# A change to a kernel

A Trainium2 kernel in raw Bass. Each change is traced through the code before it is run; then its result is given, and at the end why.

## The inputs

From the reference program:

~~~python
kernel_name = 'mk_xattn_seq_d1_seqx_r2_d8e81a'
~~~

The reference program's inputs, by name, type and shape:

~~~text
x: float32 [32, 512, 512]
ctx_1024: float32 [32, 77, 512]
mask_BxS2_ik0: int32 [32, 77]
L0_xattn_edge_fea: float32 [1]
L0_xattn_wq: float32 [512, 512]
L0_xattn_bq: float32 [512]
L0_xattn_wk: float32 [512, 512]
L0_xattn_bk: float32 [512]
L0_xattn_wv: float32 [512, 512]
L0_xattn_bv: float32 [512]
L0_xattn_gamma: float32 [512]
L0_xattn_beta: float32 [512]
~~~

## The kernel

This version passes the check below. Parts that the changes do not touch are left out, as marked.

~~~python
from contextlib import ExitStack
import concourse.bass as bass
from concourse import mybir
F32 = mybir.dt.float32
F32R = mybir.dt.float32r
I32 = mybir.dt.int32
ALU = mybir.AluOpType
ACT = mybir.ActivationFunctionType
AX = mybir.AxisListType
P = 128
HEADS = 16
PAD = float(-2**32 + 1)
LN_EPS = 1e-5
BANK = 512
DMA = 16
def at_least(eng, sem, value):
    if isinstance(value, int) and value <= 0:
        return
    eng.wait_ge(sem, value)
def xattn(nc, x, xT, ctxT, mask, wqT, bq, wkT, bk, wvT, bv, gamma, beta, out):
    B, T, D = x.shape
    S = mask.shape[2]
    DH = D // HEADS
    KC = D // P
    NG = D // P
    HG = HEADS // NG
    TT = T // P
    HH = HEADS // 2
    ROWS = HH * S
    NT = -(-ROWS // P)
    VW = DH + 1
    SCALE = float(DH) ** -0.5
    GS = HG * (S + 1)
    CB = 8
    KDMA = 3 * HG * DMA
    QDMA = 3 * DMA
    CR = CB * S
    CHUNKS = B // CB
    HB = CB // 2
    HR = HB * S
    KS = 5
    SW = S + 1
    QW = 3 * DH
    assert HG == 4
    VT = -(-CR // P)
    v_n = [min(P, CR - P * j) for j in range(VT)]
    assert HR <= BANK and D == 512 and T == 512 and B % CB == 0
    tile_rows = [min(P, ROWS - P * i) for i in range(NT)]
# ... lines 49 to 51 left out
    VCOLS = max(tile_cols)
# ... lines 53 to 57 left out
    k_dram = nc.dram_tensor("k_scratch", (B, P, 2, NG, S), F32, kind="Internal").ap()
    v_dram = nc.dram_tensor("v_scratch", (B * S, HEADS * VW), F32, kind="Internal").ap()
    v_rows = v_dram.rearrange("(b s) (h w) -> b s h w", s=S, w=VW)
    with ExitStack() as whole:
        def sb(where, name, shape, dt):
            return where.enter_context(nc.sbuf_tensor(name, shape, dt))
        def ps(where, name, shape):
            return where.enter_context(nc.psum_tensor(name, shape, F32))
        def sem(name):
            return whole.enter_context(nc.semaphore(name))
# ... lines 68 to 70 left out
        ident = sb(whole, "ident", [P, P], F32)
        xT_raw = sb(whole, "xT_raw", [P, KC, T], F32)
# ... lines 73 to 86 left out
        x_lo_ready = sem("x_lo_ready")
# ... lines 88 to 152 left out
            def keep_of(m):
                return keep[:, m, :, :].rearrange("p i s -> p (i s)").unsqueeze(1).broadcast_to([P, HB // 2, 2 * S])
# ... lines 155 to 179 left out
                def load_keys(b):
                    if b == 0:
                        sp.wait_ge(bd_zeroed, 2)
                    for ac in range(2):
                        for h in range(3):
                            rows = slice(DH * h, DH * h + DH)
                            sp.dma_start(k_ac0[rows, ac, :, h, 0:S].bitcast(F32), k_dram[b, rows, 0, :, :]
                                         ).then_inc(k_loaded[0], DMA)
                        rows = slice(DH * ac, DH * ac + DH)
                        sp.dma_start(k_ac0[QW:P, ac, :, ac, 0:S].bitcast(F32), k_dram[b, rows, 1, :, :]
                                     ).then_inc(k_loaded[0], DMA)
                    for q in range(2):
                        sp.dma_start(k_b0[DH * q:DH * q + DH, :, 1, 0:S].bitcast(F32), k_dram[b, QW:P, 0, :, :]
                                     ).then_inc(k_loaded[0], DMA)
                        rows = slice(DH * (q + 2), DH * (q + 2) + DH)
                        sp.dma_start(k_b0[rows, :, q, 0:S].bitcast(F32), k_dram[b, rows, 1, :, :]
                                     ).then_inc(k_loaded[0], DMA)
# ... lines 197 to 532 left out
        x_loaded = sem("x_loaded")
        scale_loaded = sem("scale_loaded")
        out_stored = [sem(f"out_stored_{i}") for i in range(2)]
# ... lines 536 to 539 left out
        exp_done = sem("exp_done")
        turned = sem("turned")
        pt_ready = sem("pt_ready")
        pv_done = sem("pv_done")
        inv_ready = sem("inv_ready")
        attn_ready = sem("attn_ready")
        resid_done = sem("resid_done")
        stats_done = sem("stats_done")
        meanvar_done = sem("meanvar_done")
        var_ready = sem("var_ready")
        half_set = sem("half_set")
        rstd_ready = sem("rstd_ready")
        shift_ready = sem("shift_ready")
        normed = sem("normed")
        scaled = sem("scaled")
        out_ready = sem("out_ready")
        row_scaled = sem("row_scaled")
        row_ready = sem("row_ready")
        last_scaled = sem("last_scaled")
        last_ready = sem("last_ready")
        with ExitStack() as two:
            x_hi = [x_hi0, sb(two, "x_hi1", [P, KC, T], F32R)]
            x_lo = [x_lo0, sb(two, "x_lo1", [P, KC, T], F32R)]
            k_ac = [k_ac0, sb(two, "k_ac1", [P, 2, NG, 3, SW], F32R)]
# ... lines 564 to 569 left out
            x_rows = sb(two, "x_rows", [P, TT, D], F32)
            gamma_all = sb(two, "gamma_all", [P, D], F32)
            beta_all = sb(two, "beta_all", [P, D], F32)
# ... lines 573 to 575 left out
            meanvar = sb(two, "meanvar", [P, TT, 2], F32)
            var_eps = sb(two, "var_eps", [P, TT], F32)
            neg_mean = sb(two, "neg_mean", [P, TT], F32)
            minus_half = sb(two, "minus_half", [P, TT], F32)
            rstd = sb(two, "rstd", [P, TT], F32)
            shift = sb(two, "shift", [P, TT], F32)
            s_ps = [ps(two, f"s_ps{i}", [P, 2, BANK]) for i in range(2)]
            t_ps = ps(two, "t_ps", [P, BANK])
            q_ps = [ps(two, f"q_ps{i}", [P, BANK]) for i in range(2)]
            o_ps = ps(two, "o_ps", [P, BANK])
            X_STEPS = (2, 3, 4, 6)
            def real(b):
                return not isinstance(b, int) or 0 <= b < B
            TURNS_AHEAD = ([], [], [2], [])
            TURNS_BEHIND = ([0], [1], [3], [4])
            def is_last(b):
                return isinstance(b, int) and b == B - 1
            def is_dve_row(b, t):
                return isinstance(b, int) and (b, t) == (B - 3, TT - 1)
            def v_buffer(b, h):
                return 2 if is_last(b) and h == 1 else h
            def pool_rows(b, t):
                return b * 4 + (t + 1) - (1 if isinstance(b, int) and b > B - 3 else 0)
            def bank_of(b, t):
                return q_ps[0] if is_last(b) and t % 2 == 0 else o_ps
            def q_bank(b, g):
                return q_ps[g % 2]
            def q_of_step(s):
                half, u = (s + 2) // 4, (s + 2) % 4
                return (half + 1) // 2, (0 if half == 1 else 2) + u // 2, u % 2
            def in_phase_one(b, g=0):
                return isinstance(b, int) and b == 0 and g < 2
            def steps(eng, body):
                for a in range(-1, 4):
                    body(a, a % 2)
                with eng.Fori(2, B // 2 - 1) as pair:
                    body(pair * 2, 0)
                    body(pair * 2 + 1, 1)
                for a in range(B - 2, B + 3):
                    body(a, a % 2)
            block = two.enter_context(nc.Block())
            @block.sync
            def _(sp):
                def load_v(b, h):
                    if v_buffer(b, h) < 2:
                        at_least(sp, pv_done, b * 8 + (4 * h - 4))
                    if isinstance(b, int) and b == 0:
                        sp.wait_ge(zeros_set, 5)
                    for i, row, hd, key, n in pieces:
                        col = (hd - first_head[i]) * VW
                        sp.dma_start(v_tiles[v_buffer(b, h)][row:row + n, i, col:col + VW],
                                     v_rows[b, key:key + n, HH * h + hd, :]).then_inc(v_loaded[v_buffer(b, h)], DMA)
                def store(b, t, par):
                    if is_last(b):
                        sp.wait_ge(last_ready, t + 1)
                    elif is_dve_row(b, t):
                        sp.wait_ge(row_ready, 1)
                    else:
                        sp.wait_ge(out_ready, pool_rows(b, t))
                    sp.dma_start(out[b, P * t:P * t + P, :], y[par][:, t, :]).then_inc(out_stored[par], DMA)
                def load_keys(b, par):
                    at_least(sp, scores_done, b * 8 - 8)
# ... lines 638 to 647 left out
                    for q in range(2):
# ... lines 649 to 651 left out
                        sp.dma_start(k_b[par][rows, :, q, 0:S].bitcast(F32), k_dram[b, rows, 1, :, :]
                                     ).then_inc(k_loaded[par], DMA)
                sp.dma_start(gamma_all[:], gamma.partition_broadcast(P)).then_inc(scale_loaded, DMA)
                sp.dma_start(beta_all[:], beta.partition_broadcast(P)).then_inc(scale_loaded, DMA)
                def step(a, par):
                    if real(a + 2) and not in_phase_one(a + 1):
                        at_least(sp, x_hi_ready, a * 4 + 8)
                        at_least(sp, x_lo_ready, a * 4 + 8)
                        for k in range(KC):
                            sp.dma_start(xT_raw[:, k, :], xT[a + 2, P * k:P * k + P, :]).then_inc(xT_loaded[k], DMA)
                    if real(a - 1) and not is_last(a - 1):
                        load_v(a - 1, 1)
                    if real(a - 1):
                        at_least(sp, resid_done, a * 4 - 4)
                        sp.dma_start(x_rows[:], x[a - 1].rearrange("(t p) d -> p t d", p=P)
                                     ).then_inc(x_loaded, DMA)
                    if real(a + 1) and not in_phase_one(a + 1):
                        load_keys(a + 1, 1 - par)
                    if real(a - 3):
                        store(a - 3, 1, 1 - par)
                        store(a - 3, 2, 1 - par)
                        store(a - 3, 3, 1 - par)
                    if real(a):
                        load_v(a, 0)
                    if is_last(a):
                        load_v(a, 1)
                    if real(a - 2):
                        store(a - 2, 0, par)
                steps(sp, step)
                for par in range(2):
                    sp.wait_ge(out_stored[par], DMA * TT * B // 2)
            @block.tensor
            def _(pe):
                terms = [(0, 1), (1, 0), (0, 0)]
                def q_half(b, g, part, par, turn_between):
                    if part == 0:
                        pe.wait_ge(x_hi_ready, b * 4 + 4)
                        pe.wait_ge(x_lo_ready, b * 4 + 4)
                        at_least(pe, q_hi_ready, b * 8 + (2 * g - 2))
                        at_least(pe, q_lo_ready, b * 8 + (2 * g - 2))
# ... lines 692 to 702 left out
                def scores(b, h, t, par):
# ... lines 704 to 708 left out
                    for j in range(2):
# ... lines 710 to 714 left out
                        mm = pe.matmul(s_ps[t % 2][:, j, 2 * SW:GS], q_b[:, g, P * t:P * t + P],
                                       k_b[par][:, g, :, :].rearrange("p h s -> p (h s)"),
                                       start=False, stop=True, skip_group_check=True)
                    mm.then_inc(scores_done, 1)
                def turn(b, h, i):
                    pe.wait_ge(exp_done, b * 8 + (4 * h + 4))
                    at_least(pe, pt_ready, b * (2 * NT) + (NT * h + i))
                    w = tile_rows[i]
                    for t in range(TT):
                        mm = pe.transpose(t_ps[0:w, P * t:P * t + P],
                                          probs[h][:, t, P * i:P * i + w], ident[:, :])
                    mm.then_inc(turned, 1)
                def product(b, h, t):
                    pe.wait_ge(pt_ready, b * (2 * NT) + (NT * h + NT))
                    if v_buffer(b, h) == 2:
                        pe.wait_ge(v_loaded[2], DMA * len(pieces))
                    else:
                        pe.wait_ge(v_loaded[h], (b + 1) * (DMA * len(pieces)))
                    at_least(pe, attn_ready, b * 8 + (4 * h + t) - (1 if is_last(b) else 0))
                    for i in range(NT):
                        w, col = tile_rows[i], first_head[i] * VW
                        mm = pe.matmul(bank_of(b, t)[:, col:col + tile_cols[i]], pt[h][0:w, i, P * t:P * t + P],
                                       v_tiles[v_buffer(b, h)][0:w, i, 0:tile_cols[i]], start=(i == 0),
                                       stop=(i == NT - 1), skip_group_check=True)
                    mm.then_inc(pv_done, 1)
                def step(a, par):
                    for s in range(8):
                        h, t = s // 4, s % 4
                        ahead, g, part = q_of_step(s)
                        between = [(a - 1 + h, 1 - h, i) for i in TURNS_AHEAD[t]] if real(a - 1 + h) else []
                        if real(a + ahead) and not in_phase_one(a + ahead, g):
                            q_half(a + ahead, g, part, (par + ahead) % 2, between)
                            between = []
                        last_turns = is_last(a - 1) and h == 0
                        if last_turns:
                            product(a - 1, h, t)
                        for i in between:
                            turn(*i)
                        if real(a):
                            scores(a, h, t, par)
                        if real(a - 1 + h):
                            for i in TURNS_BEHIND[t]:
                                turn(a - 1 + h, 1 - h, i)
                        if real(a - 1) and not last_turns:
                            product(a - 1, h, t)
                steps(pe, step)
            @block.vector
            def _(dve):
                def o_heads(b, t):
                    return bank_of(b, t)[:, 0:HH * VW].rearrange("p (h w) -> p h w", w=VW)
                def invert_sums(b, h, t):
                    u = 4 * h + t
                    dve.wait_ge(pv_done, b * 8 + (u + 1))
                    dve.reciprocal(inv_sum[:, u, :], o_heads(b, t)[:, :, DH]).then_inc(inv_ready, 1)
                def scale_attn(b, h, t, par):
                    u = 4 * h + t
                    dve.wait_ge(inv_ready, b * 8 + (u + 1))
                    if h == 0:
                        if isinstance(b, int) and is_dve_row(b - 2, t):
                            dve.wait_ge(row_scaled, 1)
                        else:
                            at_least(dve, scaled, b * 4 + (t - 7))
                    dve.tensor_tensor(attn[par][:, t, HH * DH * h:HH * DH * (h + 1)].rearrange(
                                          "p (h w) -> p h w", w=DH),
                                      o_heads(b, t)[:, :, 0:DH],
                                      inv_sum[:, u, :].unsqueeze(2).broadcast_to([P, HH, DH]),
                                      ALU.mult).then_inc(attn_ready, 1)
                def row_stats(b, t, par):
                    dve.wait_ge(resid_done, b * 4 + (t + 1))
                    dve.bn_stats(stats[:, t, :], attn[par][:, t, :]).then_inc(stats_done, 1)
                def mean_and_var(b, t):
                    dve.bn_aggr(meanvar[:, t, :], stats[:, t, :]).then_inc(meanvar_done, 1)
                def row_factors(b):
                    dve.wait_ge(meanvar_done, b * 4 + 4)
                    at_least(dve, normed, b * 4)
                    dve.tensor_scalar(var_eps[:], meanvar[:, :, 1], LN_EPS, None, ALU.add
                                      ).then_inc(var_ready, 1)
                    dve.tensor_scalar(neg_mean[:], meanvar[:, :, 0], -1.0, None, ALU.mult
                                      ).then_inc(var_ready, 1)
                def scale_row(b, t, par):
                    dve.wait_ge(normed, b * 4 + (t + 1))
                    dve.wait_ge(out_stored[par], DMA * TT * (b // 2))
                    dve.tensor_tensor(y[par][:, t, :], attn[par][:, t, :], gamma_all[:], ALU.mult
                                      ).then_inc(row_scaled, 1)
                    dve.wait_ge(row_scaled, 1)
                    dve.tensor_tensor(y[par][:, t, :], y[par][:, t, :], beta_all[:], ALU.add
                                      ).then_inc(row_ready, 1)
                def add_row(b, t, par):
                    dve.wait_ge(attn_ready, b * 8 + (5 + t))
                    dve.wait_ge(x_loaded, b * DMA + DMA)
                    dve.tensor_tensor(attn[par][:, t, :], attn[par][:, t, :], x_rows[:, t, :], ALU.add
                                      ).then_inc(resid_done, 1)
                def finish_output(par):
                    dve.wait_ge(var_ready, B * 2)
                    dve.wait_ge(out_stored[par], DMA * TT * ((B - 1) // 2))
                    for t in range(TT):
                        dve.scalar_tensor_tensor(out=y[par][:, t, :], in0=attn[par][:, t, :],
                                                 scalar=neg_mean[:, t:t + 1], in1=gamma_all[:],
                                                 op0=ALU.add, op1=ALU.mult).then_inc(last_scaled, 1)
                    dve.wait_ge(rstd_ready, B)
                    for t in range(TT):
                        dve.wait_ge(last_scaled, t + 1)
                        dve.scalar_tensor_tensor(out=y[par][:, t, :], in0=y[par][:, t, :],
                                                 scalar=rstd[:, t:t + 1], in1=beta_all[:],
                                                 op0=ALU.mult, op1=ALU.add).then_inc(last_ready, 1)
                def q_low(b, g):
                    dve.wait_ge(q_hi_ready, b * 8 + (2 * g + 2))
                    dve.scalar_tensor_tensor(out=q_c[0:QW, g, :], in0=q_bank(b, g)[0:QW, :], scalar=bq_col[0:QW, g:g + 1],
                                             in1=q_a[0:QW, g, :], op0=ALU.add, op1=ALU.subtract
                                             ).then_inc(q_lo_ready, 1)
                    dve.scalar_tensor_tensor(out=q_b[DH:2 * DH, g, :], in0=q_bank(b, g)[QW:P, :],
                                             scalar=bq_col[QW:P, g:g + 1], in1=q_b[QW:P, g, :],
                                             op0=ALU.add, op1=ALU.subtract).then_inc(q_lo_ready, 1)
                def score_heads(t):
                    return s_ps[t % 2][:, :, 0:GS].rearrange("p j (h s) -> p j h s", s=SW)[:, :, :, 0:S]
# ... lines 830 to 834 left out
                def subtract_max(b, h, t):
                    u = 4 * h + t
                    dve.wait_ge(max_ready, b * 8 + (u + 1))
                    if t == 0:
                        at_least(dve, turned, b * (2 * NT) + (NT * h - NT))
                    dve.tensor_tensor(probs[h][:, t, :].rearrange("p (j h s) -> p j h s", j=2, s=S), score_heads(t),
                                      row_max[:, u, :].rearrange("p (j h) -> p j h", j=2).unsqueeze(3).broadcast_to(
                                          [P, 2, HG, S]), ALU.subtract).then_inc(shifted, 1)
                def step(a, par):
                    for s in range(8):
                        h, t = s // 4, s % 4
                        last = None
                        if s == 0 and real(a - 2):
                            last = (a - 2, 1, 3)
                        if s > 0 and real(a - 1):
                            last = (a - 1, (s - 1) // 4, (s - 1) % 4)
                        if last is not None:
                            invert_sums(*last)
                        ending = (is_last(a - 1) and s >= 6) or (is_last(a - 2) and s == 0)
                        t_end = (s - 6) % 8
                        if ending:
                            add_row(B - 1, t_end, (B - 1) % 2)
                        if last is not None:
                            scale_attn(*last, par if s == 0 else 1 - par)
                        if s % 2 == 0:
                            ahead, g, part = q_of_step((s - 1) % 8)
                            behind = a - 1 if s == 0 else a
                            if real(behind + ahead) and not in_phase_one(behind + ahead, g):
                                q_low(behind + ahead, g)
                        if ending:
                            row_stats(B - 1, t_end, (B - 1) % 2)
                            if s == 0:
                                add_row(B - 1, TT - 1, (B - 1) % 2)
                            dve.wait_ge(stats_done, (B - 1) * 4 + (t_end + 1))
                            mean_and_var(B - 1, t_end)
                            if s == 0:
                                row_stats(B - 1, TT - 1, (B - 1) % 2)
                                dve.wait_ge(stats_done, B * 4)
                                mean_and_var(B - 1, TT - 1)
                                row_factors(B - 1)
                                finish_output((B - 1) % 2)
                        if is_last(a - 1) and s == 0:
                            scale_row(B - 3, TT - 1, 1 - par)
                        rows = None
                        if real(a - 2) and s < 2 and not is_last(a - 2):
                            rows = (a - 2, 2 + s)
                            row_stats(*rows, par)
                        if real(a - 1) and s >= 6 and not is_last(a - 1):
                            rows = (a - 1, s - 6)
                            row_stats(*rows, 1 - par)
                        if rows is not None:
                            dve.wait_ge(stats_done, rows[0] * 4 + (rows[1] + 1))
                        if real(a):
                            maximum(a, h, t)
                        if rows is not None:
                            mean_and_var(*rows)
                        if real(a):
                            subtract_max(a, h, t)
                        if s == 1 and real(a - 2) and not is_last(a - 2):
                            row_factors(a - 2)
                dve.wait_ge(scale_loaded, 2 * DMA)
                steps(dve, step)
            @block.gpsimd
            def _(pool):
                def add_rows(b, t, par):
                    pool.wait_ge(attn_ready, b * 8 + (5 + t))
                    pool.wait_ge(x_loaded, b * DMA + DMA)
                    pool.tensor_tensor(attn[par][:, t, :], attn[par][:, t, :], x_rows[:, t, :], ALU.add
                                       ).then_inc(resid_done, 1)
                def scale_rows(b, t, par):
                    pool.wait_ge(normed, b * 4 + (t + 1))
                    if t == 0:
                        at_least(pool, out_stored[par], b * (DMA * TT // 2) - par * (DMA * TT // 2))
                    pool.tensor_tensor(y[par][:, t, :], attn[par][:, t, :], gamma_all[:], ALU.mult
                                       ).then_inc(scaled, 1)
                    pool.wait_ge(scaled, pool_rows(b, t))
                    pool.tensor_tensor(y[par][:, t, :], y[par][:, t, :], beta_all[:], ALU.add).then_inc(out_ready, 1)
                def row_factors(b):
                    pool.wait_ge(var_ready, b * 2 + 2)
                    pool.tensor_tensor(rstd[:], var_eps[:], minus_half[:], ALU.pow).then_inc(rstd_ready, 1)
                    pool.wait_ge(rstd_ready, b + 1)
                    pool.tensor_tensor(shift[:], neg_mean[:], rstd[:], ALU.mult).then_inc(shift_ready, 1)
                pool.memset(k_ac[1][:].bitcast(F32), 0.0).then_inc(zeros_set, 1)
                pool.memset(k_b[1][:].bitcast(F32), 0.0).then_inc(zeros_set, 1)
                pool.memset(v_tiles[0][:], 0.0).then_inc(zeros_set, 1)
                pool.memset(v_tiles[1][:], 0.0).then_inc(zeros_set, 1)
                pool.memset(v_tiles[2][:], 0.0).then_inc(zeros_set, 1)
                pool.memset(minus_half[:], -0.5).then_inc(half_set, 1)
                pool.wait_ge(scale_loaded, 2 * DMA)
                pool.wait_ge(half_set, 1)
                def split_x(b, k, par):
                    pool.wait_ge(x_hi_ready, b * 4 + (k + 1))
                    pool.tensor_tensor(x_lo[par][:, k, :], xT_raw[:, k, :], x_hi[par][:, k, :], ALU.subtract
                                      ).then_inc(x_lo_ready, 1)
                def step(a, par):
                    for s in range(8):
                        if s == 0 and real(a - 2) and not is_last(a - 2):
                            add_rows(a - 2, 3, par)
                        if s >= 5 and real(a - 1) and not is_last(a - 1):
                            add_rows(a - 1, s - 5, 1 - par)
                        for k in range(KC):
                            if X_STEPS[k] == s and real(a + 2):
                                split_x(a + 2, k, par)
                        if s == (4 if is_last(a - 2) else 2) and real(a - 2):
                            row_factors(a - 2)
                        if s < 2 and real(a - 3) and not is_last(a - 3) and not is_dve_row(a - 3, s + 2):
                            scale_rows(a - 3, s + 2, 1 - par)
                        if s in (5, 7) and real(a - 2) and not is_last(a - 2):
                            scale_rows(a - 2, s // 7, par)
                steps(pool, step)
            @block.scalar
            def _(act):
                def exponent(b, h, t):
                    act.wait_ge(shifted, b * 8 + (4 * h + t + 1))
                    act.activation(probs[h][:, t, :], probs[h][:, t, :], ACT.Exp).then_inc(exp_done, 1)
                def high_x(b, k, par):
                    act.wait_ge(xT_loaded[k], b * DMA + DMA)
                    if k == 0:
                        at_least(act, scores_done, b * 8 - 13)
                    if k == 2:
                        at_least(act, q_done, b * 4 - 4)
                    act.copy(x_hi[par][:, k, :], xT_raw[:, k, :]).then_inc(x_hi_ready, 1)
                def high_q(b, g):
                    act.wait_ge(q_done, b * 4 + (g + 1))
# ... lines 959 to 966 left out
                def move_q(b, h):
                    act.wait_ge(q_hi_ready, b * 8 + (4 * h + 4))
                    g = slice(2 * h, 2 * h + 2)
                    act.dma_start(q_a[QW:P, g, :].bitcast(F32), q_a[0:DH, g, :].bitcast(F32)).then_inc(q_moved[h], DMA)
                    act.dma_start(q_c[QW:P, g, :].bitcast(F32), q_a[DH:2 * DH, g, :].bitcast(F32)
                                  ).then_inc(q_moved[h], DMA)
                    act.dma_start(q_b[0:DH, g, :].bitcast(F32), q_b[QW:P, g, :].bitcast(F32)).then_inc(q_moved[h], DMA)
                def copy_pt(b, h, i):
                    act.wait_ge(turned, b * (2 * NT) + (NT * h + i + 1))
                    w = tile_rows[i]
                    act.copy(pt[h][0:w, i, :], t_ps[0:w, :]).then_inc(pt_ready, 1)
                def norm(b, t, par):
                    act.wait_ge(shift_ready, b + 1)
                    act.activation(attn[par][:, t, :], attn[par][:, t, :], ACT.Identity,
                                   bias=shift[:, t:t + 1], scale=rstd[:, t:t + 1]).then_inc(normed, 1)
                def step(a, par):
                    for s in range(8):
                        h, t = s // 4, s % 4
                        if real(a - 1 + h):
                            for i in TURNS_AHEAD[t]:
                                copy_pt(a - 1 + h, 1 - h, i)
                        if s == 0:
                            if real(a - 1):
                                exponent(a - 1, 1, 3)
                        elif real(a):
                            exponent(a, (s - 1) // 4, (s - 1) % 4)
                        for k in range(KC):
                            if X_STEPS[k] == s and real(a + 2):
                                high_x(a + 2, k, par)
                        if s in (6, 7) and real(a - 2) and not is_last(a - 2):
                            norm(a - 2, s - 5, par)
                        ahead, g, part = q_of_step(s)
                        high = part == 1 and real(a + ahead) and not in_phase_one(a + ahead, g)
                        if high:
                            high_q(a + ahead, g)
                        if real(a - 1 + h):
                            for i in TURNS_BEHIND[t]:
                                copy_pt(a - 1 + h, 1 - h, i)
                        if high and g % 2 == 1:
                            move_q(a + ahead, g // 2)
                        if s == 4 and real(a - 2) and not is_last(a - 2):
                            norm(a - 2, 0, par)
                        if s == 7 and real(a - 2) and is_dve_row(a - 2, TT - 1):
                            norm(a - 2, TT - 1, par)
                        if s == 0 and real(a - 3) and not is_last(a - 3) and not is_dve_row(a - 3, TT - 1):
                            norm(a - 3, TT - 1, 1 - par)
                steps(act, step)
def kernel(x, ctx_1024, mask_BxS2_ik0, L0_xattn_edge_fea, L0_xattn_wq, L0_xattn_bq, L0_xattn_wk,
           L0_xattn_bk, L0_xattn_wv, L0_xattn_bv, L0_xattn_gamma, L0_xattn_beta):
    import numpy as np
    import concourse.bacc as bacc
    from concourse.bass_utils import run_bass_kernel_spmd
    c = np.ascontiguousarray
    B, T, D = x.shape
    S = ctx_1024.shape[1]
# ... lines 1022 to 1042 left out
    args = [nc.dram_tensor(f"in_{n}", a.shape, mybir.dt.from_np(a.dtype), kind="ExternalInput").ap()
            for n, a in arrays.items()]
    args.append(nc.dram_tensor("out_0", (B, T, D), F32, kind="ExternalOutput").ap())
# ... lines 1046 to 1050 left out
~~~

## The check

Each version is built for the chip and then run in the instruction-level simulator with its race detector on. The run must end, and the outputs must be finite and agree with the reference within bounds. A version can fail by a data race, a semaphore race, a deadlock, NaN or inf, wrong values, a read of memory that it has not written, or a refusal by the build. The simulator fills memory that was never written with NaN and refuses most reads of bytes that still belong to an earlier tile.

## Change 1, to the kernel above

~~~diff
--- before.py
+++ after.py
@@ -553,10 +553,15 @@
         normed = sem("normed")
         scaled = sem("scaled")
         out_ready = sem("out_ready")
-        row_scaled = sem("row_scaled")
-        row_ready = sem("row_ready")
         last_scaled = sem("last_scaled")
         last_ready = sem("last_ready")
+        x_last_loaded = sem("x_last_loaded")
+        x_in_bank = sem("x_in_bank")
+        tail_rstd = sem("tail_rstd")
+        tail_var = sem("tail_var")
+        tail_shift = sem("tail_shift")
+        gamma_in_bank = sem("gamma_in_bank")
+        beta_in_bank = sem("beta_in_bank")
         with ExitStack() as two:
             x_hi = [x_hi0, sb(two, "x_hi1", [P, KC, T], F32R)]
             x_lo = [x_lo0, sb(two, "x_lo1", [P, KC, T], F32R)]
@@ -590,14 +595,18 @@
             TURNS_BEHIND = ([0], [1], [3], [4])
             def is_last(b):
                 return isinstance(b, int) and b == B - 1
-            def is_dve_row(b, t):
-                return isinstance(b, int) and (b, t) == (B - 3, TT - 1)
             def v_buffer(b, h):
                 return 2 if is_last(b) and h == 1 else h
             def pool_rows(b, t):
-                return b * 4 + (t + 1) - (1 if isinstance(b, int) and b > B - 3 else 0)
+                return b * 4 + (t + 1)
             def bank_of(b, t):
-                return q_ps[0] if is_last(b) and t % 2 == 0 else o_ps
+                return (q_ps[0], q_ps[1], o_ps, t_ps)[t] if is_last(b) else o_ps
+            def last_turn_bank(i):
+                return t_ps if i == 0 else s_ps[(i - 1) // 2][:, (i - 1) % 2, :]
+            def x_bank(t):
+                return s_ps[1 - t // 2][:, t % 2, :]
+            LAST = B - 1
+            LAST_PAR = LAST % 2
             def q_bank(b, g):
                 return q_ps[g % 2]
             def q_of_step(s):
@@ -611,7 +620,7 @@
                 with eng.Fori(2, B // 2 - 1) as pair:
                     body(pair * 2, 0)
                     body(pair * 2 + 1, 1)
-                for a in range(B - 2, B + 3):
+                for a in range(B - 2, B):
                     body(a, a % 2)
             block = two.enter_context(nc.Block())
             @block.sync
@@ -626,10 +635,8 @@
                         sp.dma_start(v_tiles[v_buffer(b, h)][row:row + n, i, col:col + VW],
                                      v_rows[b, key:key + n, HH * h + hd, :]).then_inc(v_loaded[v_buffer(b, h)], DMA)
                 def store(b, t, par):
-                    if is_last(b):
-                        sp.wait_ge(last_ready, t + 1)
-                    elif is_dve_row(b, t):
-                        sp.wait_ge(row_ready, 1)
+                    if is_last(b) and t >= 2:
+                        sp.wait_ge(last_ready, t - 1)
                     else:
                         sp.wait_ge(out_ready, pool_rows(b, t))
                     sp.dma_start(out[b, P * t:P * t + P, :], y[par][:, t, :]).then_inc(out_stored[par], DMA)
@@ -659,12 +666,17 @@
                         at_least(sp, x_lo_ready, a * 4 + 8)
                         for k in range(KC):
                             sp.dma_start(xT_raw[:, k, :], xT[a + 2, P * k:P * k + P, :]).then_inc(xT_loaded[k], DMA)
-                    if real(a - 1) and not is_last(a - 1):
+                    if real(a - 1):
                         load_v(a - 1, 1)
                     if real(a - 1):
                         at_least(sp, resid_done, a * 4 - 4)
                         sp.dma_start(x_rows[:], x[a - 1].rearrange("(t p) d -> p t d", p=P)
                                      ).then_inc(x_loaded, DMA)
+                    if is_last(a):
+                        sp.wait_ge(x_lo_ready, B * KC)
+                        sp.dma_start(xT_raw[:], x[LAST].rearrange("(t p) d -> p t d", p=P)
+                                     ).then_inc(x_last_loaded, DMA)
+                        load_v(a, 1)
                     if real(a + 1) and not in_phase_one(a + 1):
                         load_keys(a + 1, 1 - par)
                     if real(a - 3):
@@ -673,11 +685,15 @@
                         store(a - 3, 3, 1 - par)
                     if real(a):
                         load_v(a, 0)
-                    if is_last(a):
-                        load_v(a, 1)
                     if real(a - 2):
                         store(a - 2, 0, par)
                 steps(sp, step)
+                for t in range(1, TT):
+                    store(LAST - 2, t, LAST_PAR)
+                for t in range(TT):
+                    store(LAST - 1, t, 1 - LAST_PAR)
+                for t in (0, 2, 1, 3):
+                    store(LAST, t, LAST_PAR)
                 for par in range(2):
                     sp.wait_ge(out_stored[par], DMA * TT * B // 2)
             @block.tensor
@@ -724,13 +740,33 @@
                         mm = pe.transpose(t_ps[0:w, P * t:P * t + P],
                                           probs[h][:, t, P * i:P * i + w], ident[:, :])
                     mm.then_inc(turned, 1)
+                def last_turn(i):
+                    pe.wait_ge(exp_done, LAST * 8 + 8)
+                    if i == 0:
+                        pe.wait_ge(pt_ready, LAST * (2 * NT) + NT)
+                    w = tile_rows[i]
+                    for t in range(TT):
+                        mm = pe.transpose(last_turn_bank(i)[0:w, P * t:P * t + P],
+                                          probs[1][:, t, P * i:P * i + w], ident[:, :])
+                    mm.then_inc(turned, 1)
+                def x_into_bank(t):
+                    pe.wait_ge(x_last_loaded, DMA)
+                    pe.matmul(x_bank(t), ident[:, :], xT_raw[:, t, :], start=True, stop=True).then_inc(x_in_bank, 1)
                 def product(b, h, t):
                     pe.wait_ge(pt_ready, b * (2 * NT) + (NT * h + NT))
                     if v_buffer(b, h) == 2:
                         pe.wait_ge(v_loaded[2], DMA * len(pieces))
                     else:
                         pe.wait_ge(v_loaded[h], (b + 1) * (DMA * len(pieces)))
-                    at_least(pe, attn_ready, b * 8 + (4 * h + t) - (1 if is_last(b) else 0))
+                    if is_last(b):
+                        if h == 0 and t == 2:
+                            pe.wait_ge(attn_ready, b * 8)
+                        if h == 0 and t == 3:
+                            pe.wait_ge(pt_ready, b * (2 * NT) + NT + 1)
+                        if h == 1:
+                            pe.wait_ge(attn_ready, b * 8 + (t + 1))
+                    else:
+                        at_least(pe, attn_ready, b * 8 + (4 * h + t))
                     for i in range(NT):
                         w, col = tile_rows[i], first_head[i] * VW
                         mm = pe.matmul(bank_of(b, t)[:, col:col + tile_cols[i]], pt[h][0:w, i, P * t:P * t + P],
@@ -745,9 +781,6 @@
                         if real(a + ahead) and not in_phase_one(a + ahead, g):
                             q_half(a + ahead, g, part, (par + ahead) % 2, between)
                             between = []
-                        last_turns = is_last(a - 1) and h == 0
-                        if last_turns:
-                            product(a - 1, h, t)
                         for i in between:
                             turn(*i)
                         if real(a):
@@ -755,9 +788,18 @@
                         if real(a - 1 + h):
                             for i in TURNS_BEHIND[t]:
                                 turn(a - 1 + h, 1 - h, i)
-                        if real(a - 1) and not last_turns:
+                        if real(a - 1):
                             product(a - 1, h, t)
                 steps(pe, step)
+                product(LAST, 0, 0)
+                product(LAST, 0, 1)
+                for i in range(NT):
+                    last_turn(i)
+                product(LAST, 0, 2)
+                product(LAST, 0, 3)
+                for t in range(TT):
+                    product(LAST, 1, t)
+                    x_into_bank(t)
             @block.vector
             def _(dve):
                 def o_heads(b, t):
@@ -770,10 +812,7 @@
                     u = 4 * h + t
                     dve.wait_ge(inv_ready, b * 8 + (u + 1))
                     if h == 0:
-                        if isinstance(b, int) and is_dve_row(b - 2, t):
-                            dve.wait_ge(row_scaled, 1)
-                        else:
-                            at_least(dve, scaled, b * 4 + (t - 7))
+                        at_least(dve, scaled, b * 4 + (t - 7))
                     dve.tensor_tensor(attn[par][:, t, HH * DH * h:HH * DH * (h + 1)].rearrange(
                                           "p (h w) -> p h w", w=DH),
                                       o_heads(b, t)[:, :, 0:DH],
@@ -791,32 +830,38 @@
                                       ).then_inc(var_ready, 1)
                     dve.tensor_scalar(neg_mean[:], meanvar[:, :, 0], -1.0, None, ALU.mult
                                       ).then_inc(var_ready, 1)
-                def scale_row(b, t, par):
-                    dve.wait_ge(normed, b * 4 + (t + 1))
-                    dve.wait_ge(out_stored[par], DMA * TT * (b // 2))
-                    dve.tensor_tensor(y[par][:, t, :], attn[par][:, t, :], gamma_all[:], ALU.mult
-                                      ).then_inc(row_scaled, 1)
-                    dve.wait_ge(row_scaled, 1)
-                    dve.tensor_tensor(y[par][:, t, :], y[par][:, t, :], beta_all[:], ALU.add
-                                      ).then_inc(row_ready, 1)
-                def add_row(b, t, par):
-                    dve.wait_ge(attn_ready, b * 8 + (5 + t))
-                    dve.wait_ge(x_loaded, b * DMA + DMA)
-                    dve.tensor_tensor(attn[par][:, t, :], attn[par][:, t, :], x_rows[:, t, :], ALU.add
+                def tail_factors(b, lo, hi):
+                    dve.wait_ge(meanvar_done, b * 4 + hi)
+                    dve.wait_ge(normed, b * 4 - 4 + hi)
+                    dve.tensor_scalar(var_eps[:, lo:hi], meanvar[:, lo:hi, 1], LN_EPS, None, ALU.add
+                                      ).then_inc(tail_var, 1)
+                    dve.tensor_scalar(neg_mean[:, lo:hi], meanvar[:, lo:hi, 0], -1.0, None, ALU.mult
+                                      ).then_inc(tail_var, 1)
+                def read_out(b, h, t, par):
+                    invert_sums(b, h, t)
+                    scale_attn(b, h, t, par)
+                def add_last_row(t):
+                    dve.wait_ge(attn_ready, LAST * 8 + (5 + t))
+                    dve.wait_ge(x_in_bank, t + 1)
+                    dve.tensor_tensor(attn[LAST_PAR][:, t, :], attn[LAST_PAR][:, t, :], x_bank(t), ALU.add
                                       ).then_inc(resid_done, 1)
-                def finish_output(par):
-                    dve.wait_ge(var_ready, B * 2)
-                    dve.wait_ge(out_stored[par], DMA * TT * ((B - 1) // 2))
-                    for t in range(TT):
-                        dve.scalar_tensor_tensor(out=y[par][:, t, :], in0=attn[par][:, t, :],
-                                                 scalar=neg_mean[:, t:t + 1], in1=gamma_all[:],
-                                                 op0=ALU.add, op1=ALU.mult).then_inc(last_scaled, 1)
-                    dve.wait_ge(rstd_ready, B)
-                    for t in range(TT):
-                        dve.wait_ge(last_scaled, t + 1)
-                        dve.scalar_tensor_tensor(out=y[par][:, t, :], in0=y[par][:, t, :],
-                                                 scalar=rstd[:, t:t + 1], in1=beta_all[:],
-                                                 op0=ALU.mult, op1=ALU.add).then_inc(last_ready, 1)
+                def tail_stats(b, t, par):
+                    row_stats(b, t, par)
+                    dve.wait_ge(stats_done, b * 4 + (t + 1))
+                    mean_and_var(b, t)
+                def finish_row(t):
+                    dve.wait_ge(tail_var, 2 * t + 6)
+                    dve.wait_ge(gamma_in_bank, 1)
+                    dve.wait_ge(out_stored[LAST_PAR], DMA * TT * (LAST // 2))
+                    dve.scalar_tensor_tensor(out=y[LAST_PAR][:, t, :], in0=attn[LAST_PAR][:, t, :],
+                                             scalar=neg_mean[:, t:t + 1], in1=q_ps[0][:, :],
+                                             op0=ALU.add, op1=ALU.mult).then_inc(last_scaled, 1)
+                    dve.wait_ge(beta_in_bank, 1)
+                    dve.wait_ge(tail_rstd, t + 3)
+                    dve.wait_ge(last_scaled, t - 1)
+                    dve.scalar_tensor_tensor(out=y[LAST_PAR][:, t, :], in0=y[LAST_PAR][:, t, :],
+                                             scalar=rstd[:, t:t + 1], in1=q_ps[1][:, :],
+                                             op0=ALU.mult, op1=ALU.add).then_inc(last_ready, 1)
                 def q_low(b, g):
                     dve.wait_ge(q_hi_ready, b * 8 + (2 * g + 2))
                     dve.scalar_tensor_tensor(out=q_c[0:QW, g, :], in0=q_bank(b, g)[0:QW, :], scalar=bq_col[0:QW, g:g + 1],
@@ -850,10 +895,6 @@
                             last = (a - 1, (s - 1) // 4, (s - 1) % 4)
                         if last is not None:
                             invert_sums(*last)
-                        ending = (is_last(a - 1) and s >= 6) or (is_last(a - 2) and s == 0)
-                        t_end = (s - 6) % 8
-                        if ending:
-                            add_row(B - 1, t_end, (B - 1) % 2)
                         if last is not None:
                             scale_attn(*last, par if s == 0 else 1 - par)
                         if s % 2 == 0:
@@ -861,25 +902,11 @@
                             behind = a - 1 if s == 0 else a
                             if real(behind + ahead) and not in_phase_one(behind + ahead, g):
                                 q_low(behind + ahead, g)
-                        if ending:
-                            row_stats(B - 1, t_end, (B - 1) % 2)
-                            if s == 0:
-                                add_row(B - 1, TT - 1, (B - 1) % 2)
-                            dve.wait_ge(stats_done, (B - 1) * 4 + (t_end + 1))
-                            mean_and_var(B - 1, t_end)
-                            if s == 0:
-                                row_stats(B - 1, TT - 1, (B - 1) % 2)
-                                dve.wait_ge(stats_done, B * 4)
-                                mean_and_var(B - 1, TT - 1)
-                                row_factors(B - 1)
-                                finish_output((B - 1) % 2)
-                        if is_last(a - 1) and s == 0:
-                            scale_row(B - 3, TT - 1, 1 - par)
                         rows = None
-                        if real(a - 2) and s < 2 and not is_last(a - 2):
+                        if real(a - 2) and s < 2:
                             rows = (a - 2, 2 + s)
                             row_stats(*rows, par)
-                        if real(a - 1) and s >= 6 and not is_last(a - 1):
+                        if real(a - 1) and s >= 6:
                             rows = (a - 1, s - 6)
                             row_stats(*rows, 1 - par)
                         if rows is not None:
@@ -890,10 +917,26 @@
                             mean_and_var(*rows)
                         if real(a):
                             subtract_max(a, h, t)
-                        if s == 1 and real(a - 2) and not is_last(a - 2):
+                        if s == 1 and real(a - 2):
                             row_factors(a - 2)
+                        if s == 7 and is_last(a):
+                            tail_factors(a - 1, 0, 2)
                 dve.wait_ge(scale_loaded, 2 * DMA)
                 steps(dve, step)
+                read_out(LAST - 1, 1, 3, 1 - LAST_PAR)
+                tail_stats(LAST - 1, 2, 1 - LAST_PAR)
+                read_out(LAST, 0, 0, LAST_PAR)
+                tail_stats(LAST - 1, 3, 1 - LAST_PAR)
+                tail_factors(LAST - 1, 2, 4)
+                for t in range(1, TT):
+                    read_out(LAST, 0, t, LAST_PAR)
+                for t in range(TT):
+                    read_out(LAST, 1, t, LAST_PAR)
+                    add_last_row(t)
+                    tail_stats(LAST, t, LAST_PAR)
+                    tail_factors(LAST, t, t + 1)
+                    if t >= 2:
+                        finish_row(t)
             @block.gpsimd
             def _(pool):
                 def add_rows(b, t, par):
@@ -926,22 +969,43 @@
                     pool.wait_ge(x_hi_ready, b * 4 + (k + 1))
                     pool.tensor_tensor(x_lo[par][:, k, :], xT_raw[:, k, :], x_hi[par][:, k, :], ALU.subtract
                                       ).then_inc(x_lo_ready, 1)
+                def tail_factors(lo, hi, n):
+                    pool.wait_ge(tail_var, 2 * n)
+                    pool.tensor_tensor(rstd[:, lo:hi], var_eps[:, lo:hi], minus_half[:, lo:hi], ALU.pow
+                                       ).then_inc(tail_rstd, 1)
+                    pool.wait_ge(tail_rstd, n)
+                    pool.tensor_tensor(shift[:, lo:hi], neg_mean[:, lo:hi], rstd[:, lo:hi], ALU.mult
+                                       ).then_inc(tail_shift, 1)
                 def step(a, par):
                     for s in range(8):
-                        if s == 0 and real(a - 2) and not is_last(a - 2):
+                        if s == 0 and real(a - 2):
                             add_rows(a - 2, 3, par)
-                        if s >= 5 and real(a - 1) and not is_last(a - 1):
+                        if s >= 5 and real(a - 1):
                             add_rows(a - 1, s - 5, 1 - par)
                         for k in range(KC):
                             if X_STEPS[k] == s and real(a + 2):
                                 split_x(a + 2, k, par)
-                        if s == (4 if is_last(a - 2) else 2) and real(a - 2):
+                        if s == 2 and real(a - 2):
                             row_factors(a - 2)
-                        if s < 2 and real(a - 3) and not is_last(a - 3) and not is_dve_row(a - 3, s + 2):
+                        if s < 2 and real(a - 3):
                             scale_rows(a - 3, s + 2, 1 - par)
-                        if s in (5, 7) and real(a - 2) and not is_last(a - 2):
+                        if is_last(a):
+                            if 3 <= s < 7:
+                                scale_rows(a - 2, s - 3, par)
+                        elif s in (5, 7) and real(a - 2):
                             scale_rows(a - 2, s // 7, par)
                 steps(pool, step)
+                tail_factors(0, 2, 1)
+                add_rows(LAST - 1, 3, 1 - LAST_PAR)
+                scale_rows(LAST - 1, 0, 1 - LAST_PAR)
+                tail_factors(2, 4, 2)
+                for t in range(1, TT):
+                    scale_rows(LAST - 1, t, 1 - LAST_PAR)
+                for t in range(3):
+                    tail_factors(t, t + 1, t + 3)
+                scale_rows(LAST, 0, LAST_PAR)
+                tail_factors(3, 4, 6)
+                scale_rows(LAST, 1, LAST_PAR)
             @block.scalar
             def _(act):
                 def exponent(b, h, t):
@@ -974,9 +1038,15 @@
                 def copy_pt(b, h, i):
                     act.wait_ge(turned, b * (2 * NT) + (NT * h + i + 1))
                     w = tile_rows[i]
-                    act.copy(pt[h][0:w, i, :], t_ps[0:w, :]).then_inc(pt_ready, 1)
+                    bank = last_turn_bank(i) if is_last(b) and h == 1 else t_ps
+                    act.copy(pt[h][0:w, i, :], bank[0:w, :]).then_inc(pt_ready, 1)
                 def norm(b, t, par):
-                    act.wait_ge(shift_ready, b + 1)
+                    if isinstance(b, int) and b == LAST - 1:
+                        act.wait_ge(tail_shift, t // 2 + 1)
+                    elif is_last(b):
+                        act.wait_ge(tail_shift, t + 3)
+                    else:
+                        act.wait_ge(shift_ready, b + 1)
                     act.activation(attn[par][:, t, :], attn[par][:, t, :], ACT.Identity,
                                    bias=shift[:, t:t + 1], scale=rstd[:, t:t + 1]).then_inc(normed, 1)
                 def step(a, par):
@@ -993,7 +1063,7 @@
                         for k in range(KC):
                             if X_STEPS[k] == s and real(a + 2):
                                 high_x(a + 2, k, par)
-                        if s in (6, 7) and real(a - 2) and not is_last(a - 2):
+                        if s in (6, 7) and real(a - 2) and not is_last(a):
                             norm(a - 2, s - 5, par)
                         ahead, g, part = q_of_step(s)
                         high = part == 1 and real(a + ahead) and not in_phase_one(a + ahead, g)
@@ -1004,13 +1074,29 @@
                                 copy_pt(a - 1 + h, 1 - h, i)
                         if high and g % 2 == 1:
                             move_q(a + ahead, g // 2)
-                        if s == 4 and real(a - 2) and not is_last(a - 2):
+                        if s == 4 and real(a - 2) and not is_last(a):
                             norm(a - 2, 0, par)
-                        if s == 7 and real(a - 2) and is_dve_row(a - 2, TT - 1):
-                            norm(a - 2, TT - 1, par)
-                        if s == 0 and real(a - 3) and not is_last(a - 3) and not is_dve_row(a - 3, TT - 1):
+                        if is_last(a) and 3 <= s < 7:
+                            norm(a - 2, s - 3, par)
+                        if s == 0 and real(a - 3):
                             norm(a - 3, TT - 1, 1 - par)
                 steps(act, step)
+                exponent(LAST, 1, 3)
+                norm(LAST - 1, 0, 1 - LAST_PAR)
+                copy_pt(LAST, 1, 0)
+                copy_pt(LAST, 1, 1)
+                norm(LAST - 1, 1, 1 - LAST_PAR)
+                for i in range(2, NT):
+                    copy_pt(LAST, 1, i)
+                norm(LAST - 1, 2, 1 - LAST_PAR)
+                norm(LAST - 1, 3, 1 - LAST_PAR)
+                act.wait_ge(scale_loaded, 2 * DMA)
+                act.wait_ge(attn_ready, LAST * 8 + 5)
+                act.copy(q_ps[0][:, :], gamma_all[:]).then_inc(gamma_in_bank, 1)
+                norm(LAST, 0, LAST_PAR)
+                act.wait_ge(attn_ready, LAST * 8 + 6)
+                act.copy(q_ps[1][:, :], beta_all[:]).then_inc(beta_in_bank, 1)
+                norm(LAST, 1, LAST_PAR)
 def kernel(x, ctx_1024, mask_BxS2_ik0, L0_xattn_edge_fea, L0_xattn_wq, L0_xattn_bq, L0_xattn_wk,
            L0_xattn_bk, L0_xattn_wv, L0_xattn_bv, L0_xattn_gamma, L0_xattn_beta):
     import numpy as np
~~~

### Trace

1. The hunks, in order.
 - Semaphores: `row_scaled`/`row_ready` go; seven are added (`x_last_loaded`, `x_in_bank`, three `tail_*`, two `*_in_bank`).
 - Helpers: `is_dve_row` goes, `pool_rows` loses its -1, `bank_of` gives the last batch four banks, `last_turn_bank` and `x_bank` are new, `steps` ends at B-1.
 - SP: stores, the load of `x[LAST]` into `xT_raw`, `load_v(LAST,1)` moved up, trailing stores.
 - PE: `last_turn`, `x_into_bank`, product waits, a tail.
 - DVE: `tail_factors`, `read_out`, `add_last_row`, `finish_row`, a tail.
 - Pool: `tail_factors`, earlier `scale_rows`, a tail.
 - ACT: `copy_pt` bank, `norm` waits, a tail with gamma and beta copied to `q_ps`.

2. Names and space. Every use of `is_dve_row`, `row_scaled`, `row_ready`, `add_row`, `finish_output` and `scale_row` on printed lines is removed. PSUM is unchanged: s_ps 4 banks, t_ps 1, q_ps 2, o_ps 1, in all 8. No SBUF tensor is added. Inside the Fori, `a` is not an int, so `is_last(a)` is False and the ordinary branch is built.

3. Coverage with L = B-1. PE at a=L does scores(L,·), turns (L-1,1,·) and (L,0,·), and all eight products of L-1. The tail adds products (L,0,0..3), five last turns and (L,1,0..3), so `pv_done` ends at L*8+8 in the order u=0..7. DVE at a=L reads (L-2,1,3) and (L-1) up to (1,2); the tail reads (L-1,1,3) and then L. ACT at a=L does exponents to (L,1,2); the tail does (L,1,3). Nothing is skipped or doubled.

4. Are `normed` and `scaled` still in row order? ACT at a=L: norm(L-3,3) at s=0, norm(L-2,0..3) at s=3..6, then the tail (L-1,0..3), (L,0), (L,1). Pool: scale_rows(L-3,2), (L-3,3) at s=0,1, (L-2,0..3) at s=3..6, then (L-1,0..3), (L,0), (L,1). `scaled` equals b*4+t+1 throughout, so the -1 in `pool_rows` had to go with the DVE row. `scale_attn(L,0,t)` waits for `scaled` at L*4+t-7 = (L-2)*4+t+1, exactly the reader of that attn row.

5. Is the `q_ps` reuse safe? `product(L,0,0)` and `(L,0,1)` have no attn wait. The last projections there are g=2 and g=3 of L. By `q_of_step`, high_q(L,3) is issued in ACT s=1 and q_low(L,3) in DVE s=2. The products wait for `pt_ready` L*10+5, whose copies depend on exp of (L,0,3), itself behind subtract_max(L,0,3) in DVE s=3. The Trainium skill's PSUM page makes ScalarE and VectorE strict FIFO queues. The waits within `scores` and `q_half` are partly left out; the printed chain passes through later work of both readers.

6. `o_ps` and `t_ps`: product(L,0,2) waits for `attn_ready` L*8, the read of (L-1,1,3). Product(L,0,3) into t_ps waits for `pt_ready` L*10+6, which is copy_pt(L,1,0) out of t_ps. The h=1 products wait for `attn_ready` L*8+t+1, the h=0 read of the same bank. All four banks have their reader named.

7. Last turns. The TURNS lists show NT=5. Banks: i=0 t_ps, 1 and 2 s_ps[0], 3 and 4 s_ps[1]. `exp_done` L*8+8 follows `shifted` L*8+8, so the score banks have been read. Only i=0 needs `pt_ready` L*10+5 for t_ps, and it has it. Copies wait for `turned` L*10+5+i+1, and `last_turn` increments once per i. pt[1] is overwritten after products (L-1,1,·), which precede the turns on PE; matmuls complete in program order.

8. `x_bank`: t=0,1 use s_ps[1][0,1] (turns 3,4); t=2,3 use s_ps[0][0,1] (turns 1,2). `x_into_bank(0)` follows product(L,1,0), which waited for `pt_ready` L*10+10, so all copies are done. Ident and xT_raw are both F32, output 512 columns, one bank, start=True. ident.T @ x gives x.

9. Is xT_raw free and right? SP waits for `x_lo_ready` B*KC; split_x itself waits for `x_hi_ready`, so both readers have finished. `x[LAST]` as p t d is [128,4,512], the shape of xT_raw as D=T=512. PE waits for the whole 16 of `x_last_loaded`, a semaphore with one DMA.

10. `resid_done` has two engines incrementing. DVE's first add of L comes after tail_stats(L-1,3), which waited for L*4, so Pool's increments are all in. `add_last_row` has one PSUM input and one SBUF input: legal.

11. Tail factors. `tail_var` goes 2 (L-1, 0:2), 4 (2:4), 6, 8, 10, 12. Pool waits 2n with n=1,2,3,4,5,6: equal. `norm(L-1,t)` needs `tail_shift` t//2+1; `norm(L,t)` needs t+3: 3 and 4. Overwrites: DVE waits for `normed` b*4-4+hi before writing columns lo:hi, so norm(b-1,·) has used shift and rstd, and Pool had read var_eps and neg_mean before that. At a=L, s=7 the value is (L-2)*4+2, reached at ACT s=4.

12. Could the waits form a cycle? DVE s=6 row_stats(L-1,0) needs Pool s=5's first add, behind scale_rows(L-2,0..1), behind ACT norms at s=3,4, behind exponents up to (L,0,3) from DVE s=3: earlier work. In the tail, product(L,0,3) needs ACT copy_pt(L,1,0), behind norm(L-1,0), behind Pool's first factors from DVE s=7. norm(L-1,2) needs `tail_var` 4, which DVE gives after read_out(L,0,0); that needs only product(L,0,0). Finish_row(3) needs `tail_rstd` 6, behind Pool's scale_rows(L,0), behind norm(L,0), behind `attn_ready` L*8+5, already given. SP's trailing stores ask for rows in the order produced; rows 2 and 3 of L take `last_ready` 1 and 2. No cycle appears.

13. Gamma and beta banks. ACT writes q_ps[0] after `attn_ready` L*8+5, the (L,1,0) read, and q_ps[1] after +6; no later product uses either bank. The copies are fp32, the 4-byte write PSUM takes. In finish_row one tensor input is PSUM and the other SBUF. `tail_var` 2t+6 is 10 and 12, `tail_rstd` t+3 is 5 and 6, `last_scaled` t-1 is 1 and 2: all match. (attn-mean)*gamma*rstd+beta is the same arithmetic.

14. Can `out_stored[LAST_PAR]` be met by the wrong stores? store(L,0) needs Pool's scale_rows(L,0), which waited for L*32-32 with L odd, equal to 64*(L//2): all earlier stores of that parity. So L's own stores cannot fill DVE's wait.

15. Weighing. No fault was found. The riskiest new access is the last batch's product into q_ps[1], closed by `pt_ready` L*10+5 behind ACT and DVE work issued after the last q reads; next the gamma copy, closed by `act.wait_ge(attn_ready, LAST * 8 + 5)`. The forecast is that it passes, with the left-out score waits as the main doubt.

Verdict before the run: it passes the check (chance of passing: 86 in 100).

### Result

The version passed the check. It also gave the right result on a Trainium2 chip.

## Why change 1 passed

A near version failed with a data race:

~~~text
RaceCondition: Single-core race (core 0)
READ(neg_mean) without proper synchronization with prior op WRITE(neg_mean) which is DVE instruction #1773, but this READ is only synchronized with DVE instructions through #1771.
Prior Instruction I-5761 : DVE TensorScalarPtr out=[dt.float32@neg_mean_set+2:[[4, 128], [1, 1]]] in=[dt.float32@meanvar_set+4:[[8, 128], [2, 1]], -1] op0=AluOpType.mult reverse0=False op1=AluOpType.bypass reverse1=False apply_transpose=False is_tensor_scalar_addr=False is_scalar_tensor_tensor=False is_tensor_tensor_scan=False negate_second_output=False  update:S[tail_var]++1
[cut]
~~~

From that version to this one:

~~~diff
--- before.py
+++ after.py
@@ -851,4 +851,5 @@
                     mean_and_var(b, t)
                 def finish_row(t):
+                    dve.wait_ge(tail_var, 2 * t + 6)
                     dve.wait_ge(gamma_in_bank, 1)
                     dve.wait_ge(out_stored[LAST_PAR], DMA * TT * (LAST // 2))
~~~

The easiest place to break is the new `finish_row(t)`. `tail_factors(LAST, t, t + 1)` ends with a DVE write of `neg_mean`, and the next DVE compute instruction, for t = 2 and 3, is the `scalar_tensor_tensor` taking `scalar=neg_mean[:, t:t + 1]`. Between them stand only sequencer waits. The wait `dve.wait_ge(tail_var, 2 * t + 6)` orders them: `tail_var` reaches 2 and 4 for `LAST - 1`, then 6, 8, 10, 12 for the last batch, so 10 and 12 include the write just issued.

The near version lacks only that line. Its message names a DVE write of `neg_mean_set+2` from `meanvar_set+4` with `update:S[tail_var]`: column 2, so t = 2. The read was synchronized only through #1771, the write is #1773. The reader is likely `finish_row(2)`; the text is cut. The remaining waits on `gamma_in_bank` and `out_stored` do not cover this write.

The deciding rule is in the Trainium skill's VectorE page: the DRAIN does not make a same-engine read-after-write safe, and a `[P,1]` scalar operand was measured stale without a semaphore. The message shows the detector enforcing it. The earlier kernel had `dve.wait_ge(var_ready, B * 2)` in `finish_output`. The near version on a chip: not run.

The trace in hindsight. The forecast was right. Step 13 held the deciding count, "`tail_var` 2t+6 is 10 and 12", but treated it only as a match of numbers: it did not say that the wait guards DVE against its own preceding write, and step 15 ranked the `q_ps` banks as the riskiest access instead.

Step 12 is false in "that needs only product(L,0,0)": `scale_attn(LAST, 0, 0, …)` also waits for `scaled` at L*4-7, which Pool's `scale_rows(L-2, 0)` at s=3 supplies, so no cycle follows.

Step 5 rested partly on the left-out `scores` and `q_half`. The pass settles those waits for the simulator; the reported chip result shows right output on the chip.

To carry over. When a tail is rewritten so that a VectorE instruction reads a per-partition scalar which the preceding VectorE instruction wrote, check for a wait on that write's own semaphore at the count it produces. Program order on the engine does not protect the read.
